# A change to a kernel

A Trainium2 kernel in raw Bass for eight cores. Each change is traced through the code before it is run; then its result is given, and at the end why.

## The inputs

From the reference program:

~~~python
kernel_name = 'mk_macaron_d1_jaxref_1024_f2a6c1'
def setup_inputs(seed: int = 0):
    np.random.seed(seed)
    _w = jnp.asarray
    def _L0_attn_setup():
        import jax, jax.numpy as jnp
        import numpy as np
        DIM = 1024
        HEADS = 16
        KDIM = DIM // 2
        VDIM = DIM
        DK = KDIM // HEADS
        DV = VDIM // HEADS
        LOW = 16
        NORMALIZER = 16.0
        EPS = 1e-05
        B, T = (2, 4096)
        def _gla_scan(q, k, v, gk):
            scale = DK ** (-0.5)
            def step(h, inp):
                qt, kt, vt, gt = inp
                h = h * jnp.exp(gt)[..., None] + kt[..., None] * vt[..., None, :]
                ot = jnp.einsum('bhk,bhkv->bhv', qt * scale, h)
                return (h, ot)
            h0 = jnp.zeros((q.shape[0], HEADS, DK, DV), q.dtype)
            xs = tuple((jnp.moveaxis(a, 1, 0) for a in (q, k, v, gk)))
            _, o = jax.lax.scan(step, h0, xs)
            return jnp.moveaxis(o, 0, 1)
        key = jax.random.key(seed)
        ks = jax.random.split(key, 9)
        def lin(k, sh, fan_in):
            return jax.random.normal(k, sh, jnp.float32) * fan_in ** (-0.5)
        return {'x': jax.random.normal(ks[0], (B, T, DIM), jnp.float32), 'Wq': lin(ks[1], (DIM, KDIM), DIM), 'Wk': lin(ks[2], (DIM, KDIM), DIM), 'Wv': lin(ks[3], (DIM, VDIM), DIM), 'Wgk1': lin(ks[4], (DIM, LOW), DIM), 'Wgk2': lin(ks[5], (LOW, KDIM), LOW), 'bgk2': jnp.zeros((KDIM,), jnp.float32), 'Wg': lin(ks[6], (DIM, VDIM), DIM), 'gnw': jnp.ones((DV,), jnp.float32), 'Wo': lin(ks[7], (VDIM, DIM), VDIM)}
    _L0_attn_in = _L0_attn_setup()
    def _L0_ffn_setup():
        import jax, jax.numpy as jnp
        import numpy as np
        INT8_MAX = 127.0
        def _absmax_scale(x, axes):
            amax = jnp.max(jnp.abs(x), axis=axes, keepdims=True)
            return jnp.maximum(amax, 1e-12) / INT8_MAX
        key = jax.random.key(seed)
        k1, k2 = jax.random.split(key)
        lhs = jax.random.normal(k1, (4, 8192, 1024), dtype=jnp.float32)
        rhs = jax.random.normal(k2, (1024, 1024), dtype=jnp.float32)
        return {'lhs': lhs, 'rhs': rhs}
    _L0_ffn_in = _L0_ffn_setup()
    _d = {
        "L0_attn_x": _L0_attn_in["x"],
        "L0_attn_Wq": _L0_attn_in["Wq"],
        "L0_attn_Wk": _L0_attn_in["Wk"],
        "L0_attn_Wv": _L0_attn_in["Wv"],
        "L0_attn_Wgk1": _L0_attn_in["Wgk1"],
        "L0_attn_Wgk2": _L0_attn_in["Wgk2"],
        "L0_attn_bgk2": _L0_attn_in["bgk2"],
        "L0_attn_Wg": _L0_attn_in["Wg"],
        "L0_attn_gnw": _L0_attn_in["gnw"],
        "L0_attn_Wo": _L0_attn_in["Wo"],
        "L0_ffn_rhs": _L0_ffn_in["rhs"],
    }
    _x0 = _d["L0_attn_x"]
    _d["L0_attn_x"] = jax.random.normal(jax.random.fold_in(jax.random.key(seed), 1), (1, 16384, 1024), dtype=_x0.dtype)
    del _x0
    return _d
~~~

## The kernel

This version passes the check below. Parts that the changes do not touch are left out, as marked.

~~~python
import contextlib
import numpy as np
import concourse.bass as bass
import concourse.mybir as mybir
from concourse.bass_utils import run_bass_kernel_spmd
F32 = mybir.dt.float32
BF16 = mybir.dt.bfloat16
I32 = mybir.dt.int32
AF = mybir.ActivationFunctionType
ALU = mybir.AluOpType
AX = mybir.AxisListType
D = 1024
H = 16
DK = 32
DV = 64
KD = 512
LOW = 16
EPS = 1e-5
SCALE = DK ** -0.5
NORM = 16.0
ROUND = 12582912.0
GMIN = -40.0
class Signal:
    def __init__(self, sem, keys):
        self.sem = sem
# ... lines 26 to 30 left out
def build_program(ntm=16, ntp=6):
    NP, NM = ntp // 2, ntm // 2
    NR = NP + NM
# ... lines 34 to 37 left out
    wk_d = nc.dram_tensor("wk", [D, KD], F32, kind="ExternalInput")
    wv_d = nc.dram_tensor("wv", [D, D], F32, kind="ExternalInput")
    wgk1_d = nc.dram_tensor("wgk1", [D, LOW], F32, kind="ExternalInput")
    wgk2_d = nc.dram_tensor("wgk2", [LOW, KD], F32, kind="ExternalInput")
    bgk2_d = nc.dram_tensor("bgk2", [KD], F32, kind="ExternalInput")
    wg_d = nc.dram_tensor("wg", [D, D], F32, kind="ExternalInput")
    gnw_d = nc.dram_tensor("gnw", [DV], F32, kind="ExternalInput")
    wo_d = nc.dram_tensor("wo", [D, D], F32, kind="ExternalInput")
    wf_d = nc.dram_tensor("wf", [D, D], F32, kind="ExternalInput")
    x2_d = nc.dram_tensor("x2s", [ntm * 128, D], F32)
    o_d = nc.dram_tensor("os", [ntm * 128, 2 * D], BF16)
# ... lines 49 to 51 left out
    sb = lambda name, cols, dt=F32: ctx.enter_context(nc.sbuf_tensor(name, [128, cols], dt))
    sem = lambda name: ctx.enter_context(nc.semaphore(name))
    WF = sb("WF", 8 * D, BF16)
    WQ = sb("WQ", 2 * 8 * KD, BF16)
    WK = sb("WK", 2 * 8 * KD, BF16)
    WV = sb("WV", 2 * 8 * D, BF16)
    WG = sb("WG", 2 * 8 * D, BF16)
    WG1 = sb("WG1", 8 * 2 * LOW, BF16)
    WG2 = sb("WG2", KD)
    BG = sb("BG", 4)
    GNP = sb("GNP", 1)
    ABC = sb("ABC", D)
# ... lines 64 to 70 stand in the diff
    SCR = sb("SCR", D)
    T1 = sb("T1", D, BF16)
    UQT = sb("UQT", 2 * D, BF16)
    UTH = sb("UTH", 8 * 256, BF16)
    UTL = sb("UTL", 8 * 256, BF16)
    ZS = sb("ZS", 256)
    BC = sb("BC", 4 * 256)
    EP = sb("EP", 4 * 256)
    QT = sb("QT", 4 * 256)
    KT = sb("KT", 4 * 256)
    KHN = sb("KHN", KD)
    VS = sb("VS", 2 * D)
    AM = sb("AM", 16 * 128)
    HS = sb("HS", 4 * DV)
    HBD = sb("HBD", 4 * 128)
    GS = sb("GS", 8 * 256)
    GT = sb("GT", 512)
    R0 = sb("R0", D)
    OFS = sb("OFS", 2 * D, BF16)
    BN = sb("BN", 24)
# ... lines 91 to 104 stand in the diff
    fronts = [(n, il) for n in range(NR) for il in range(2)]
    main = [(r, il) for r in range(NP, NR) for il in range(2)]
    halves = lambda keys: [k + (h,) for k in keys for h in range(2)]
    rounds = [(r,) for r in range(NR)]
# ... lines 109 to 112 left out
    def signal(name, keys):
        S[name] = Signal(sem(name), keys)
    for nm in ("t_uq", "t_u", "v_t1", "v_x2", "v_var2", "v_u", "v_ul", "a_uq", "a_istd2", "a_uh"):
        signal(nm, fronts)
    for nm in ("t_tk", "t_s", "v_h", "a_khn"):
        signal(nm, fronts[:-1])
    for nm in ("t_f1", "v_f1", "t_v", "a_v"):
        signal(nm, halves(fronts))
    for nm in ("t_z", "t_gk", "a_z", "a_abs", "a_l", "a_ep", "a_em", "v_m", "v_bc", "v_var", "a_istd"):
        signal(nm, rounds)
    for nm in ("t_q", "v_qt"):
        signal(nm, halves(mains))
    for nm in ("t_k", "v_kt"):
        signal(nm, halves(rounds))
# ... lines 127 to 157 stand in the diff
    def done(ins, name, *key):
        s = S[name]
# ... lines 160 to 165 stand in the diff
        return 3 if il == 0 else (4 if is_main(r) else 7)
    unit_bank, unit_free, unit_ends = {}, {}, []
    def plan_unit(key, end):
        unit_bank[key] = len(unit_ends) % 2
        unit_free[key] = unit_ends[-2] if len(unit_ends) > 1 else None
        unit_ends.append(end)
    def plan_f1(n, il):
        for h in range(2):
            plan_unit(("f", n, il, h), ("v_f1", n, il, h))
    def plan_v(r, il, h):
        plan_unit(("v", r, il, h), ("a_v", r, il, h))
# ... lines 177 to 183 stand in the diff
            for h in range(2):
# ... lines 185 to 197 left out
    for t in range(ntm):
# ... lines 199 to 235 stand in the diff
                ins = e.matmul(ps, UQT[:, il * D + dt * 128:il * D + (dt + 1) * 128],
                               WF[:, dt * D + h * 512:dt * D + (h + 1) * 512], start=(dt == 0), stop=(dt == 7))
            done(ins, "t_f1", n, il, h)
    def pe_u(e, n, il):
        e.wait_ge(*at("v_u", n, il))
        if n > NP:
# ... lines 242 to 250 stand in the diff
                              src[:, dt * 128:(dt + 1) * 128], IDF[:, :])
        done(ins, "t_u", n, il)
    def pe_v(e, r, il, h):
# ... lines 254 to 260 stand in the diff
            for dt in range(8):
                c = lo * 8 * D + dt * D + h * 512
                ins = e.matmul(ps, x[:, dt * 256 + il * 128:dt * 256 + (il + 1) * 128], WV[:, c:c + 512],
                               start=(n == 0), stop=(n == 23))
                n += 1
        done(ins, "t_v", r, il, h)
# ... lines 267 to 273 stand in the diff
                    dt = 4 * c + g
                    ins = e.matmul(bank(5)[g * 32:(g + 1) * 32, 0:256], WG1[:, dt * 32:(dt + 1) * 32],
                                   x[:, dt * 256:(dt + 1) * 256], start=(x is UTH and c == 0),
                                   stop=(x is UTL and c == 1), tile_position=(0, g * 32))
        done(ins, "t_z", r)
    def pe_gk(e, r):
        e.wait_ge(*at("a_z", r))
        if r > 0:
            e.wait_ge(*at("v_h", r - 1, 1))
# ... lines 283 to 286 left out
    def pe_qk(e, nm, w, r, u):
        ps = unit(e, nm, r, u)
        if nm == "k" and r == 0 and u == 0:
            e.wait_ge(*at("g_wk", 7))
        if nm == "q" and r == NP and u == 0:
            e.wait_ge(*at("g_lo", "wq", 7))
        for m in range(2):
            mc = 2 * u + m
            n = 0
            for lo, x in ((0, UTH), (0, UTL), (1, UTH)):
                for dt in range(8):
                    c = lo * 8 * KD + dt * KD + mc * 128
                    ins = e.matmul(ps[:, m * 256:(m + 1) * 256], w[:, c:c + 128], x[:, dt * 256:(dt + 1) * 256],
# ... lines 300 to 306 stand in the diff
            e.wait_ge(*at("g_lo", "wg", 7))
        for m in range(2):
            j = (2 * (u % 2) + m) * 2 + pr
            n = 0
            for lo, x in ((0, UTH), (0, UTL), (1, UTH)):
                for dt in range(8):
                    c = lo * 8 * D + dt * D + j * 128
# ... lines 314 to 326 stand in the diff
        done(ins, "t_tk", r, il)
    def pe_s(e, r, il):
# ... lines 329 to 331 left out
        if not is_main(r):
            if r > 0 and il == 0:
                e.wait_ge(*at("v_h", r - 1, 0))
        else:
            if il == 0 and r == NP:
                e.wait_ge(*at("v_h", r - 1, 1))
            if il == 1 and r + 1 < NR:
                e.wait_ge(*at("v_ul", r + 1, 0))
        for mc in range(4):
            for hh in range(4):
                h = mc * 4 + hh
                ins = e.matmul(bank(b)[hh * 32:(hh + 1) * 32, mc * DV:(mc + 1) * DV],
                               KHN[:, h * 32:(h + 1) * 32], VS[:, il * D + h * DV:il * D + (h + 1) * DV],
                               start=True, stop=True, tile_position=(0, hh * 32))
        done(ins, "t_s", r, il)
    def pe_a(e, r, il):
        e.wait_ge(*at("v_qt", r, 1))
# ... lines 349 to 355 stand in the diff
                cols = slice(mc * 256 + il * 128, mc * 256 + (il + 1) * 128)
                ins = e.matmul(bank(4 + hh)[:, mc * 128:(mc + 1) * 128], KT[rows, cols], QT[rows, cols],
                               start=True, stop=True, tile_position=(hh * 32, 0))
        done(ins, "t_a", r, il)
    def pe_o(e, r, il):
        e.wait_ge(*at("v_am", r, il))
        e.wait_ge(*at("a_v", r, il, 1))
        if il == 0:
            if r + 1 < NR:
                e.wait_ge(*at("a_khn", r, 1))
# ... lines 366 to 372 stand in the diff
                    h = mc * 4 + hh
                    e.matmul(bank(2 + pr)[par * 64:(par + 1) * 64, mc * 128:(mc + 1) * 128],
                             VS[:, il * D + h * DV:il * D + (h + 1) * DV],
# ... lines 376 to 378 left out
        for mc in range(4):
            for pr in range(2):
                rows = slice(pr * 64, (pr + 1) * 64)
                ins = e.matmul(bank(2 + pr)[:, mc * 128:(mc + 1) * 128], HBD[rows, mc * 128:(mc + 1) * 128],
                               QT[rows, mc * 256 + il * 128:mc * 256 + (il + 1) * 128],
                               start=False, stop=(mc == 3), tile_position=(pr * 64, 0), skip_group_check=True)
        done(ins, "t_o", r, il)
    def pe_ms(e, r, il):
        if il == 0:
# ... lines 388 to 406 stand in the diff
                for j in range(8):
                    b = xo + (j % 2) * 512 + (j // 2) * 128
                    c = lo * 8 * D + j * D + h * 512
                    ins = e.matmul(ps, OT[t % 4][:, b:b + 128], WV[:, c:c + 512], start=(n == 0), stop=(n == 23))
                    n += 1
# ... lines 412 to 417 stand in the diff
        done(ins, "t_uqb", t)
# ... lines 419 to 435 stand in the diff
            more = r + 1 < NR
            pe_v(e, r, 0, 0)
# ... lines 438 to 443 stand in the diff
            pe_v(e, r, 1, 1)
            if not is_main(r):
                pe_uq(e, r + 1, 0)
# ... lines 447 to 474 left out
            if more:
                pe_tk(e, r, 1)
# ... lines 477 to 491 stand in the diff
            if t <= ntm:
# ... lines 493 to 497 left out
    def dve_setup(e):
        e.memset(HS[:, :], 0.0)
        e.memset(KHN[:, 0:128], 1.0)
# ... lines 501 to 558 stand in the diff
        e.bn_stats(BN[:, il * 12:il * 12 + 6], src[:, 0:512])
        e.bn_stats(BN[:, il * 12 + 6:il * 12 + 12], src[:, 512:1024])
        e.drain()
        return e.bn_aggr(MV[:, 2 * il:2 * il + 2], BN[:, il * 12:il * 12 + 12])
    def dve_stats(e, n):
        for il in range(2):
            dst = (YB, SCR)[il]
# ... lines 566 to 585 left out
        for il in range(2):
            y = (YB, SCR)[il]
            e.tensor_scalar(y[:, :], y[:, :], AA[:, il:il + 1], ROUND, ALU.mult, op1=ALU.add)
    def dve_magic(e, n, il):
        if il == 1:
            e.wait_ge(*at("t_uq", n, 0))
        elif n > 0:
            e.wait_ge(*at("t_uq", n - 1, 1))
        e.drain()
        done(e.tensor_scalar(T1[:, :], (YB, SCR)[il][:, :], -ROUND, None, ALU.add), "v_t1", n, il)
# ... lines 596 to 602 stand in the diff
        ins = e.scalar_tensor_tensor(row(il), R0[:, :], SL[:, il:il + 1], row(il), ALU.mult, ALU.add)
# ... lines 604 to 611 left out
    def dve_ul(e, n, il):
        e.wait_ge(*at("a_uh", n, il))
        cols = lambda u: u[:, :].rearrange("p (c x) -> p c x", x=256)[:, :, il * 128:(il + 1) * 128]
        ps = PS[2 + il][:, :].rearrange("p (c x) -> p c x", x=128)
        done(e.tensor_tensor(cols(UTL), ps, cols(UTH), ALU.subtract), "v_ul", n, il)
# ... lines 617 to 650 left out
    def dve_h(e, r, il):
# ... lines 652 to 657 left out
        hs = HS[:, :].rearrange("p (c x) -> p c x", x=DV)
        last = EP[:, :].rearrange("p (c x) -> p c x", x=256)[:, :, il * 128 + 127:il * 128 + 128]
        done(e.tensor_tensor(hs, hs, last.broadcast_to([128, 4, DV]), ALU.mult), "v_h", r, il)
# ... lines 661 to 664 left out
    def dve_gs(e, r, u):
# ... lines 666 to 688 stand in the diff
            ps = bank(h) if t % 2 == 0 else bank(6 + h)
            done(e.tensor_tensor(x[:, c], x[:, c], ps, ALU.add), "v_x3", t, h)
# ... lines 691 to 718 left out
            done(e.tensor_tensor(R0[:, c], bank(2 + h), ABC[:, c], ALU.mult), "v_f2", t, h)
        e.drain()
        done(e.scalar_tensor_tensor(x, R0[:, :], STB[:, 8 + t % 4:9 + t % 4], x, ALU.mult, ALU.add), "v_y", t)
    def vector_body(e):
        dve_setup(e)
        for il in range(2):
            dve_apply(e, 0, il)
        for il in range(2):
# ... lines 727 to 737 stand in the diff
                dve_magic(e, r + 1, 0)
            if r > NP:
# ... lines 740 to 771 left out
            dve_gs(e, r, 1)
# ... lines 773 to 787 stand in the diff
            if t < ntm:
# ... lines 789 to 791 left out
    def act_istd(e, n):
        e.wait_ge(*at("v_var", n))
        e.activation(LNV, MV[:, 1:4:2], AF.Ln, bias=EPS)
        e.drain()
        done(e.activation(IST, LNV, AF.Exp, scale=-0.5), "a_istd", n)
# ... lines 797 to 801 left out
    def act_uq(e, n, il):
        e.wait_ge(*at("t_uq", n, il))
        done(e.copy(UQT[:, il * D:(il + 1) * D], bank(6 + il).bitcast(BF16)), "a_uq", n, il)
    def act_uh(e, n, il):
        e.wait_ge(*at("t_u", n, il))
        done(e.copy(UTH[:, :].rearrange("p (c x) -> p c x", x=256)[:, :, il * 128:(il + 1) * 128],
                    PS[2 + il][:, :].rearrange("p (c x) -> p c x", x=128)), "a_uh", n, il)
# ... lines 809 to 845 left out
    def act_sq(e, r, il):
# ... lines 847 to 849 left out
        e.drain()
# ... lines 851 to 864 stand in the diff
        n = (r - NP) * 2 + il
        e.wait_ge(*((d_o, 16 * n) if n > 0 else (d_gwo, 32 * 8)))
        done(e.copy(OFS[:, 0:D], R0[:, :]), "a_ofh", r, il)
    def act_istdb(e, t):
        e.wait_ge(*at("v_varb", t))
        i = t % 2
        e.activation(STB[:, 4 + i:5 + i], MV[:, 2 * i + 1:2 * i + 2], AF.Ln, bias=EPS)
        e.drain()
        done(e.activation(STB[:, 2 + i:3 + i], STB[:, 4 + i:5 + i], AF.Exp, scale=-0.5), "a_istdb", t)
# ... lines 874 to 907 stand in the diff
            act_uh(e, 0, il)
        for r in range(NR):
            more = r + 1 < NR
            act_v(e, r, 0, 0)
            if r > NP:
                act_rs(e, r - 1, 1)
# ... lines 914 to 919 stand in the diff
            act_v(e, r, 1, 0)
# ... lines 921 to 943 left out
            act_g(e, r, 2)
# ... lines 945 to 959 stand in the diff
                act_istdb(e, t)
            if t <= ntm:
                act_uqb(e, t - 1)
    def gpsimd_body(e):
        e.iota(ST[:, 1:2].bitcast(I32), [[0, 1]], channel_multiplier=1)
# ... lines 965 to 979 stand in the diff
            w, c = todo[i]
            ncol = KD if w == "wq" else D
            if i >= 4:
                e.wait_ge(*at("g_lo", *todo[i - 4]))
            e.dma_start(STG[i % 4][:, 0:ncol], dram[w][c * 128:(c + 1) * 128, :]).then_inc(d_gst[i % 4], 16)
        for i in range(3):
            load(i)
        for i, (w, c) in enumerate(todo):
# ... lines 988 to 998 left out
            else:
                dst = WQ if w == "wq" else WG
# ... lines 1001 to 1009 left out
        for r in range(NP - 1, NR):
            for il in range(2):
                if (r, il) == (NP - 1, 0) or (r, il) == (NR - 1, 1):
                    continue
                e.wait_ge(*at("v_h", r, il))
                if is_main(r):
                    e.wait_ge(*at("t_o", r, il))
                src = HS[:, :].rearrange("p (c x) -> p c x", x=DV)
                dst = HBD[:, :].rearrange("p (c y x) -> p c y x", y=2, x=DV)
# ... lines 1019 to 1021 left out
    def x_load(e, n, il):
        if n > 0:
            e.wait_ge(*at("v_u", n - 1, il))
            if is_main(n - 1):
                e.wait_ge(d_x2[il], 16 * (n - NP))
        e.dma_start(row(il), x_d[(2 * n + il) * 128:(2 * n + il + 1) * 128, :]).then_inc(d_x[il], 16)
    def x_spill(e, n, il):
        t = (n - NP) * 2 + il
        e.wait_ge(*at("v_x2", n, il))
        e.dma_start(x2_d[t * 128:(t + 1) * 128, :], row(il)).then_inc(d_x2[il], 16)
    def o_store(e, r, il):
# ... lines 1033 to 1058 stand in the diff
                    x_spill(e, n, il)
            if n + 1 < NR:
# ... lines 1061 to 1065 left out
        e.wait_ge(*at("t_v", NR - 1, 1, 1))
        e.wait_ge(d_gwo, 32 * 8)
        for c in range(8):
            e.dma_start(WV[:, c * D:(c + 1) * D], woh_d[c * 128:(c + 1) * 128, :]).then_inc(d_wo, 16)
# ... lines 1070 to 1083 stand in the diff
        block.tensor(tensor_body)
# ... lines 1085 to 1092 left out
def kernel(L0_attn_x, L0_attn_Wq, L0_attn_Wk, L0_attn_Wv, L0_attn_Wgk1,
# ... lines 1094 to 1102 left out
    ws = {
# ... lines 1104 to 1107 left out
    ws = {k: np.ascontiguousarray(np.asarray(v, dtype=np.float32))
          for k, v in ws.items()}
# ... lines 1110 to 1116 left out
~~~

## The check

Each version is built for the chip and then run in the instruction-level simulator with its race detector on. The run must end, and the outputs must be finite and agree with the reference within bounds. A version can fail by a data race, a semaphore race, a deadlock, NaN or inf, wrong values, a read of memory that it has not written, or a refusal by the build. The simulator fills memory that was never written with NaN and refuses most reads of bytes that still belong to an earlier tile. The race detector takes semaphore waits and drains, with what follows from them, as order. Queue order serves between TensorE's matmuls and transposes, except in the row-tile case below; on another engine it does not order a compute instruction's write after an earlier compute instruction's read, whatever the distance. It also counts as data races, when nothing orders them, two engines on one PSUM bank and 32-partition quadrant, reads included; two matmuls from different row tiles of one tiling mode into one bank and quadrant; and two Pool instructions in which different Q7 cores both read or both write the same 16 partitions, the cores being counted from each operand's start partition. A wait on an engine's compute instruction covers its earlier compute instructions. Most reads of SBUF or PSUM bytes last written under another tensor's name are refused, padding included.

## Change 1, to the kernel above

~~~diff
--- before.py
+++ after.py
@@ -64,7 +64,8 @@
     IDF = sb("IDF", 128)
     IDB = sb("IDB", 128, BF16)
     MASK = sb("MASK", 128, BF16)
-    ONESB = sb("ONESB", 128)
+    MEAN = sb("MEAN", 32)
+    BACK = sb("BACK", 128)
     PAR = sb("PAR", 2)
     XS = sb("XS", 2 * D)
     YB = sb("YB", D)
@@ -91,14 +92,16 @@
     MV = sb("MV", 4)
     ST = sb("ST", 16)
     STB = sb("STB", 16)
+    AMC = sb("AMC", 64)
     AMX8, RS8, SL8 = sb("AMX8", 8), sb("RS8", 8), sb("SL8", 8)
     PS = [ctx.enter_context(nc.psum_tensor(f"PS{i}", [128, 1024], F32)) for i in range(4)]
     def bank(i, n=1):
         return PS[i // 2][:, (i % 2) * 512:(i % 2 + n) * 512]
     WFS = WG[:, :].bitcast(F32)
-    WKS = WQ[:, :].bitcast(F32)
     STG = [AM[:, 0:D], AM[:, D:2 * D], GS[:, 0:D], GS[:, D:2 * D]]
-    ABX, DG = KT, QT
+    WVS = STG + [WQ[:, c * 2 * D:(c + 1) * 2 * D].bitcast(F32) for c in range(4)]
+    WKS = [STG[c // 2][:, (c % 2) * KD:(c % 2 + 1) * KD] for c in range(8)]
+    DG, DGS = QT, VS
     W1S = BC[:, 0:8 * LOW]
     OT = [WQ[:, i * 2 * D:(i + 1) * 2 * D] for i in range(4)]
     X2 = [WK[:, i * 2 * D:(i + 1) * 2 * D].bitcast(F32) for i in range(4)]
@@ -127,31 +130,38 @@
     for nm in ("t_a", "t_o", "v_am", "a_ofh", "v_ofl"):
         signal(nm, main)
     signal("g_hbd", [(NP - 1, 1)] + main[:-1])
-    for nm in ("a_sq", "t_ms", "a_ms", "a_rs", "v_of"):
+    for nm in ("a_sq", "a_rb", "v_or", "v_of"):
         signal(nm, halves(main))
+    for nm in ("t_ms", "a_rs", "t_rb"):
+        signal(nm, main)
     for nm in ("t_g", "a_g", "v_gc", "a_sg"):
         signal(nm, units)
     for nm in ("t_wo", "v_x3", "t_f2", "v_f2"):
         signal(nm, halves(tiles))
     for nm in ("v_varb", "a_istdb", "v_t1b", "t_uqb", "a_uqb", "v_y"):
         signal(nm, tiles)
-    for nm in ("g_const", "v_const", "t_abt", "v_dg", "t_bc", "a_rsb", "v_wf"):
+    for nm in ("g_const", "v_const", "v_w1", "v_sl", "v_dg", "t_rsb", "a_dgs", "t_abc", "a_abc"):
         signal(nm, [()])
     chunks8 = [(c,) for c in range(8)]
-    for nm in ("a_wvh", "v_wvl", "g_wkh", "g_wk", "v_wfm"):
+    A_ROUND = (0, 2, 4, 6)
+    for nm in ("a_wvh", "g_wvl", "g_wkh", "g_wk", "v_wfm"):
         signal(nm, chunks8)
+    signal("t_wft", chunks8)
+    signal("v_wft", chunks8)
+    signal("a_wfm", [(c,) for c in A_ROUND])
+    signal("a_wfr", [(c,) for c in A_ROUND])
+    signal("v_wfr", [(c,) for c in range(8) if c not in A_ROUND])
     signal("g_hi", [(w, c) for w in ("wq", "wg", "wo") for c in range(8)])
     signal("g_lo", [(w, c) for w in ("wq", "wg", "wo") for c in range(8)])
     signal("g_sc", chunks8)
-    signal("a_abw", chunks8)
-    signal("v_abw", chunks8[1:])
     d_x, d_x2 = [sem("d_x0"), sem("d_x1")], [sem("d_x20"), sem("d_x21")]
     d_wf = [sem(f"d_wf{c}") for c in range(8)]
     d_wk = [sem(f"d_wk{c}") for c in range(2)]
-    d_st = [sem(f"d_st{c}") for c in range(4)]
+    d_wv = [sem(f"d_wv{c}") for c in range(8)]
     d_gst = [sem(f"d_gst{c}") for c in range(4)]
     d_small, d_gwo, d_wo, d_o = sem("d_small"), sem("d_gwo"), sem("d_wo"), sem("d_o")
-    d_b = [sem(f"d_b{i}") for i in range(4)]
+    d_bo = [sem(f"d_bo{i}") for i in range(4)]
+    d_bx = [sem(f"d_bx{i}") for i in range(4)]
     d_y = [sem(f"d_y{i}") for i in range(4)]
     def at(name, *key):
         return S[name].sem, S[name].when[key]
@@ -160,6 +170,8 @@
         s.passed += 1
         assert s.when[key] == s.passed, (name, key)
         ins.then_inc(s.sem, 1)
+    def ms_bank(r, il):
+        return 4 if (r, il) == main[-1] else 6
     def is_main(r):
         return r >= NP
     def state_bank(r, il):
@@ -177,7 +189,6 @@
     def plan_k(r, u):
         plan_unit(("k", r, u), ("v_kt", r, u))
     plan_f1(0, 0)
-    plan_f1(0, 1)
     for r in range(NR):
         more = r + 1 < NR
         for il in range(2):
@@ -199,37 +210,51 @@
         if t % 2 == 0:
             for h in range(2):
                 plan_unit(("w", t, h), ("v_x3", t, h))
+    def f1_bank(n, il, h):
+        return bank(2 + h) if (n, il) == (0, 1) else bank(unit_bank["f", n, il, h])
     def unit(e, *key):
         if unit_free[key] is not None:
             e.wait_ge(*at(*unit_free[key]))
         return bank(unit_bank[key])
     def pe_setup(e):
         e.wait_ge(*at("v_const"))
-        e.wait_ge(*at("v_abw", 7))
-        for j in range(8):
-            ins = e.transpose(bank(4 + j // 4)[:, (j % 4) * 128:(j % 4 + 1) * 128],
-                              ABX[:, j * 128:(j + 1) * 128], IDF[:, :])
-        done(ins, "t_abt")
+        for c in range(8):
+            e.wait_ge(d_wf[c], 16)
+            if c >= 2:
+                e.wait_ge(*at("v_wft", c - 2))
+            for j in range(8):
+                ins = e.transpose(bank(2 * (c % 2) + j // 4)[:, (j % 4) * 128:(j % 4 + 1) * 128],
+                                  WFS[:, c * D + j * 128:c * D + (j + 1) * 128], IDF[:, :])
+            done(ins, "t_wft", c)
         e.wait_ge(*at("v_dg"))
-        for i, src in enumerate((DG, ABX)):
-            for h in range(2):
-                ins = e.matmul(bank(4 + 2 * i + h), KHN[:, 0:128], src[:, h * 512:(h + 1) * 512],
-                               start=True, stop=True)
-        done(ins, "t_bc")
+        for h in range(2):
+            ins = e.matmul(bank(4 + h), KHN[:, 0:128], DG[:, h * 512:(h + 1) * 512], start=True, stop=True)
+        done(ins, "t_rsb")
+        pe_uq(e, 0, 0)
+        pe_uq(e, 0, 1)
+        e.wait_ge(*at("a_dgs"))
+        e.wait_ge(*at("a_uq", 0, 1))
+        for h in range(2):
+            ins = e.matmul(bank(6 + h), KHN[:, 0:128], DGS[:, h * 512:(h + 1) * 512], start=True, stop=True)
+        done(ins, "t_abc")
+        for dt in range(8):
+            e.wait_ge(*at("a_wfr" if dt in A_ROUND else "v_wfr", dt))
+            for il in range(2):
+                for h in range(2):
+                    ins = e.matmul(f1_bank(0, il, h), UQT[:, il * D + dt * 128:il * D + (dt + 1) * 128],
+                                   WF[:, dt * D + h * 512:dt * D + (h + 1) * 512], start=(dt == 0), stop=(dt == 7))
+                    if dt == 7:
+                        done(ins, "t_f1", 0, il, h)
     def pe_uq(e, n, il):
         e.wait_ge(*at("v_t1", n, il))
         if n > NP + 1:
-            e.wait_ge(*at("a_ms", n - 2, 1, 1))
-        elif n == 0:
-            e.wait_ge(*at("a_rsb"))
+            e.wait_ge(*at("a_rb", n - 2, 1, 1))
         for dt in range(8):
             ins = e.transpose(bank(6 + il).bitcast(BF16)[:, dt * 128:(dt + 1) * 128],
                               T1[:, dt * 128:(dt + 1) * 128], IDB[:, :])
         done(ins, "t_uq", n, il)
     def pe_f1(e, n, il):
         e.wait_ge(*at("a_uq", n, il))
-        if n == 0:
-            e.wait_ge(*at("v_wf"))
         for h in range(2):
             ps = unit(e, "f", n, il, h)
             for dt in range(8):
@@ -242,9 +267,9 @@
             if il == 0:
                 e.wait_ge(*at("v_am", n - 1, 1))
             else:
-                e.wait_ge(*at("a_ms", n - 1, 0, 1))
-        elif n > 0 and il == 1:
-            e.wait_ge(*at("v_h", n - 1, 1))
+                e.wait_ge(*at("a_rb", n - 1, 0, 1))
+        elif il == 1:
+            e.wait_ge(*(at("v_h", n - 1, 1) if n > 0 else at("a_abc")))
         src = (YB, SCR)[il]
         for dt in range(8):
             ins = e.transpose(bank(4 + 2 * il + dt // 4)[:, (dt % 4) * 128:(dt % 4 + 1) * 128],
@@ -254,7 +279,7 @@
         if h == 0:
             e.wait_ge(*at("v_ul", r, il))
         if r == 0 and il + h == 0:
-            e.wait_ge(*at("v_wvl", 7))
+            e.wait_ge(*at("g_wvl", 7))
         ps = unit(e, "v", r, il, h)
         n = 0
         for x, lo in ((UTH, 0), (UTH, 1), (UTL, 0)):
@@ -267,7 +292,7 @@
     def pe_z(e, r):
         e.wait_ge(*at("v_ul", r, 1))
         if r == 0:
-            e.wait_ge(*at("v_const"))
+            e.wait_ge(*at("v_w1"))
         for x in (UTH, UTL):
             for c in range(2):
                 for g in range(4):
@@ -300,7 +325,7 @@
                                    start=(n == 0), stop=(n == 23))
                     n += 1
         done(ins, "t_" + nm, r, u)
-    def pe_g(e, r, u, between=None):
+    def pe_g(e, r, u, between=()):
         pr = u // 2
         ps = unit(e, "g", r, u)
         if r == NP and u == 0:
@@ -314,13 +339,14 @@
                     ins = e.matmul(ps[:, m * 256:(m + 1) * 256], WG[:, c:c + 128], x[:, dt * 256:(dt + 1) * 256],
                                    start=(n == 0), stop=(n == 23))
                     n += 1
-            if m == 0 and between is not None:
-                between()
+                    for k, other in between:
+                        if k == 24 * m + n:
+                            other()
         done(ins, "t_g", r, u)
     def pe_tk(e, r, il):
         e.wait_ge(*at("v_kt", r, 1))
         if r > NP and il == 0:
-            e.wait_ge(*at("v_of", r - 1, 1, 1))
+            e.wait_ge(*at("v_or", r - 1, 1, 1))
         for mc in range(4):
             ins = e.transpose(bank(2)[:, mc * 128:(mc + 1) * 128],
                               KT[:, mc * 256 + il * 128:mc * 256 + (il + 1) * 128], IDF[:, :])
@@ -349,7 +375,7 @@
         if il == 0:
             e.wait_ge(*at("v_m", r))
             if r + 1 == NR:
-                e.wait_ge(*at("a_ms", r - 1, 1, 1))
+                e.wait_ge(*at("a_rb", r - 1, 1, 1))
         for mc in range(4):
             for hh in range(4):
                 rows = slice(hh * 32, (hh + 1) * 32)
@@ -366,7 +392,7 @@
             e.wait_ge(*at("v_h", r, 0))
         for pr in range(2):
             if il == 1:
-                e.wait_ge(*at("v_of", r, 0, pr))
+                e.wait_ge(*at("v_or", r, 0, pr))
             for mc in range(4):
                 for par in range(2):
                     hh = pr * 2 + par
@@ -388,19 +414,28 @@
             e.wait_ge(*at("v_am", r, 1))
         elif r + 1 < NR:
             e.wait_ge(*at("v_ul", r + 1, 1))
-        for pr in range(2):
-            e.wait_ge(*at("a_sq", r, il, pr))
-            ins = e.matmul(bank(6 + pr), ONESB[:, :], R0[:, pr * 512:(pr + 1) * 512], start=True, stop=True)
-            done(ins, "t_ms", r, il, pr)
-    def pe_wo(e, t):
-        e.wait_ge(d_b[t % 4], 32 * (t // 4 + 1))
+        for g in range(4):
+            if g % 2 == 0:
+                e.wait_ge(*at("a_sq", r, il, g // 2))
+            ins = e.matmul(bank(ms_bank(r, il))[g * 32:(g + 1) * 32, 0:256], MEAN[:, :], R0[:, g * 256:(g + 1) * 256],
+                           start=True, stop=True, tile_position=(0, g * 32))
+        done(ins, "t_ms", r, il)
+    def pe_rb(e, r, il):
+        e.wait_ge(*at("a_rs", r, il))
+        for g in range(4):
+            rows = slice(g * 32, (g + 1) * 32)
+            ins = e.matmul(bank(ms_bank(r, il) + g // 2)[:, (g % 2) * 256:(g % 2 + 1) * 256], BACK[rows, :],
+                           ZS[rows, :], start=True, stop=True, tile_position=(g * 32, 0))
+        done(ins, "t_rb", r, il)
+    def pe_wo(e, t, hs=(0, 1)):
+        e.wait_ge(d_bo[t % 4], 16 * (t // 4 + 1))
         if t == 0:
             e.wait_ge(d_wo, 32 * 8)
-        for h in range(2):
+        for h in hs:
             if t % 2 == 0:
                 ps = unit(e, "w", t, h)
             else:
-                e.wait_ge(*(at("v_x3", t - 2, h) if t > 2 else at("a_ms", NR - 1, 1, h)))
+                e.wait_ge(*(at("v_x3", t - 2, h) if t > 2 else at("a_rb", NR - 1, 0, 1)))
                 ps = bank(6 + h)
             n = 0
             for xo, lo in ((0, 0), (0, 1), (D, 0)):
@@ -412,6 +447,8 @@
             done(ins, "t_wo", t, h)
     def pe_uqb(e, t):
         e.wait_ge(*at("v_t1b", t))
+        if t < 2:
+            e.wait_ge(*at("a_rb", NR - 1, 1, 1))
         for dt in range(8):
             ins = e.transpose(bank(4 + t % 2).bitcast(BF16)[:, dt * 128:(dt + 1) * 128],
                               T1[:, dt * 128:(dt + 1) * 128], IDB[:, :])
@@ -419,17 +456,13 @@
     def pe_f2(e, t):
         e.wait_ge(*at("a_uqb", t))
         for h in range(2):
-            e.wait_ge(*(at("v_f2", t - 1, h) if t > 0 else at("v_of", NR - 1, 1, h)))
+            e.wait_ge(*(at("v_f2", t - 1, h) if t > 0 else at("v_or", NR - 1, 1, h)))
             for dt in range(8):
                 ins = e.matmul(bank(2 + h), UQT[:, (t % 2) * D + dt * 128:(t % 2) * D + (dt + 1) * 128],
                                WF[:, dt * D + h * 512:dt * D + (h + 1) * 512], start=(dt == 0), stop=(dt == 7))
             done(ins, "t_f2", t, h)
     def tensor_body(e):
         pe_setup(e)
-        for il in range(2):
-            pe_uq(e, 0, il)
-        for il in range(2):
-            pe_f1(e, 0, il)
         for il in range(2):
             pe_u(e, 0, il)
         for r in range(NR):
@@ -438,6 +471,8 @@
             if r > NP:
                 pe_ms(e, r - 1, 1)
             pe_v(e, r, 0, 1)
+            if r > NP:
+                pe_rb(e, r - 1, 1)
             pe_z(e, r)
             pe_v(e, r, 1, 0)
             pe_gk(e, r)
@@ -477,15 +512,17 @@
             pe_g(e, r, 2)
             pe_o(e, r, 0)
             pe_a(e, r, 1)
-            pe_g(e, r, 3, between=lambda: pe_ms(e, r, 0))
+            pe_g(e, r, 3, between=((24, lambda: pe_ms(e, r, 0)), (40, lambda: pe_rb(e, r, 0))))
             if more:
                 for il in range(2):
                     pe_u(e, r + 1, il)
             pe_o(e, r, 1)
             if more:
                 pe_s(e, r, 1)
-        pe_wo(e, 0)
+        pe_wo(e, 0, (0,))
         pe_ms(e, NR - 1, 1)
+        pe_wo(e, 0, (1,))
+        pe_rb(e, NR - 1, 1)
         for t in range(1, ntm + 2):
             if t < ntm:
                 pe_wo(e, t)
@@ -501,58 +538,50 @@
         for i in range(4):
             for c in range(2):
                 e.memset(PAR[i * 32:(i + 1) * 32, c:c + 1], 1.0 if i % 2 == c else 0.0)
-        for i in range(2):
-            for c in range(2):
-                e.memset(ONESB[i * 64:(i + 1) * 64, c * 64:(c + 1) * 64], 1.0 / DV if i == c else 0.0)
+        e.memset(MEAN[:, :], 0.0)
         e.wait_ge(*at("g_const"))
         colf, pidx = DG[:, 0:128].bitcast(I32), ST[:, 0:1]
         e.tensor_copy(pidx, ST[:, 1:2].bitcast(I32))
         e.drain()
         e.tensor_scalar(MASK[:, :], colf, pidx, None, ALU.is_ge)
         e.tensor_scalar(IDF[:, :], colf, pidx, None, ALU.is_equal)
-        e.tensor_scalar(IDB[:, :], colf, pidx, None, ALU.is_equal)
-        e.wait_ge(d_small, 16 * 22)
-        w1 = WG1[:, :].rearrange("p (c x) -> p c x", x=2 * LOW)
-        src = W1S.rearrange("p (c x) -> p c x", x=LOW)
-        e.tensor_copy(w1[:, :, 0:LOW], src)
-        e.drain()
-        done(e.tensor_tensor(w1[:, :, LOW:2 * LOW], src, w1[:, :, 0:LOW], ALU.subtract), "v_const")
+        done(e.tensor_scalar(IDB[:, :], colf, pidx, None, ALU.is_equal), "v_const")
+        for c in range(2):
+            e.memset(MEAN[c * 64:(c + 1) * 64, c:c + 1], 1.0 / DV)
+            for i in range(4):
+                rows = slice(i * 32, (i + 1) * 32)
+                e.tensor_copy(BACK[rows, c * 64:(c + 1) * 64],
+                              IDF[rows, i * 32 + c:i * 32 + c + 1].broadcast_to([32, 64]))
         dve_stats(e, 0)
-        for c in range(1, 8):
-            e.wait_ge(*at("a_abw", c))
-            if c > 1:
-                e.wait_ge(*at("v_abw", c - 1))
-            done(e.tensor_tensor(ABX[:, :], ABX[:, :], VS[:, (c % 2) * D:(c % 2 + 1) * D], ALU.max), "v_abw", c)
+        for c in range(8):
+            e.wait_ge(*at("t_wft", c))
+            done(e.tensor_reduce(AMC[:, c * 8:(c + 1) * 8], PS[c % 2][:, :].rearrange("p (n x) -> p n x", x=128),
+                                 AX.X, ALU.max, apply_absolute_value=True), "v_wft", c)
+        e.drain()
+        e.tensor_reduce(AMX8[:, :], AMC[:, :].rearrange("p (c n) -> p n c", n=8), AX.X, ALU.max)
+        e.drain()
+        e.tensor_scalar(SL8[:, :], AMX8[:, :], 1e-12, 1.0 / 127.0, ALU.max, op1=ALU.mult)
+        e.drain()
+        e.reciprocal(RS8[:, :], SL8[:, :])
+        done(e.tensor_scalar(AMX8[:, :], SL8[:, :], 0.5, None, ALU.mult), "v_sl")
+        e.drain()
+        done(e.tensor_tensor(DG[:, :].rearrange("p (j x) -> p j x", x=128),
+                             IDF[:, :].unsqueeze(1).broadcast_to([128, 8, 128]),
+                             RS8[:, :].unsqueeze(2).broadcast_to([128, 8, 128]), ALU.mult), "v_dg")
         dve_scales(e, 0)
-        e.wait_ge(*at("t_abt"))
-        e.drain()
-        e.tensor_reduce(AMX8[:, :], PS[2][:, :].rearrange("p (n x) -> p n x", x=128), AX.X, ALU.max,
-                        apply_absolute_value=True)
-        e.drain()
-        e.tensor_scalar(SL8[:, :], AMX8[:, :], 1e-12, 1.0 / 127.0, ALU.max, op1=ALU.mult)
-        e.drain()
-        e.reciprocal(RS8[:, :], SL8[:, :])
-        e.tensor_scalar(AMX8[:, :], SL8[:, :], 0.5, None, ALU.mult)
-        e.drain()
-        for j in range(8):
-            e.tensor_scalar(DG[:, j * 128:(j + 1) * 128], IDF[:, :], RS8[:, j:j + 1], None, ALU.mult)
-            ins = e.tensor_scalar(ABX[:, j * 128:(j + 1) * 128], IDF[:, :], AMX8[:, j:j + 1], None, ALU.mult)
-        done(ins, "v_dg")
         dve_magic(e, 0, 0)
-        e.wait_ge(*at("a_rsb"))
-        for c in range(8):
-            done(e.tensor_tensor(WFS[:, c * D:(c + 1) * D], WFS[:, c * D:(c + 1) * D], R0[:, :], ALU.mult),
-                 "v_wfm", c)
-        dve_magic(e, 0, 1)
-        for c in range(8):
-            e.wait_ge(*at("v_wfm", c))
-            ins = e.tensor_scalar(WF[:, c * D:(c + 1) * D], WFS[:, c * D:(c + 1) * D], ROUND, -ROUND,
-                                  ALU.add, op1=ALU.add)
-        done(ins, "v_wf")
-        for c in range(8):
-            e.wait_ge(*at("a_wvh", c))
-            done(e.tensor_tensor(WV[:, (8 + c) * D:(9 + c) * D], STG[c % 4], WV[:, c * D:(c + 1) * D],
-                                 ALU.subtract), "v_wvl", c)
+        e.wait_ge(*at("t_rsb"))
+        for c, back in ((0, None), (1, None), (2, 1), (3, None), (4, 3), (5, None), (6, 5), (7, None), (None, 7)):
+            if c == 2:
+                dve_magic(e, 0, 1)
+            if c is not None:
+                ws = WFS[:, c * D:(c + 1) * D]
+                done(e.tensor_tensor(ws, ws, PS[2][:, :], ALU.mult), "v_wfm", c)
+            if back is not None:
+                e.wait_ge(*at("v_wfm", back))
+                done(e.tensor_scalar(WF[:, back * D:(back + 1) * D], WFS[:, back * D:(back + 1) * D], ROUND, -ROUND,
+                                     ALU.add, op1=ALU.add), "v_wfr", back)
+        e.wait_ge(*at("a_abc"))
     def row(il):
         return XS[:, il * D:(il + 1) * D]
     def bn(e, src, il):
@@ -596,7 +625,7 @@
     def dve_apply(e, n, il):
         for h in range(2):
             e.wait_ge(*at("t_f1", n, il, h))
-            ps = bank(unit_bank["f", n, il, h])
+            ps = f1_bank(n, il, h)
             done(e.tensor_tensor(R0[:, h * 512:(h + 1) * 512], ps, ABC[:, h * 512:(h + 1) * 512], ALU.mult),
                  "v_f1", n, il, h)
         e.drain()
@@ -666,23 +695,23 @@
         e.wait_ge(*at("a_sg", r, u))
         g = GS[:, u * 512:(u + 1) * 512]
         e.tensor_tensor(g, g, GT[:, :], ALU.mult)
+    def dve_or(e, r, il):
+        for pr in range(2):
+            e.wait_ge(*at("a_rb", r, il, pr))
+            rs = R0[:, pr * 512:(pr + 1) * 512]
+            done(e.tensor_tensor(rs, rs, bank(2 + pr), ALU.mult), "v_or", r, il, pr)
     def dve_of(e, r, il):
         gs = GS[:, :].rearrange("p (j i t) -> p j i t", i=2, t=128)
+        e.drain()
         for pr in range(2):
-            if pr == 1 and il == 0:
-                dve_gs(e, r, 3)
-            e.wait_ge(*at("a_rs", r, il, pr))
-            e.drain()
-            rs = R0[:, pr * 512:(pr + 1) * 512]
-            e.tensor_tensor(rs.rearrange("p (j t) -> p j t", t=128), rs.rearrange("p (j t) -> p j t", t=128),
-                            gs[:, pr * 4:(pr + 1) * 4, il, :], ALU.mult)
-            e.drain()
-            done(e.tensor_tensor(rs, rs, bank(2 + pr), ALU.mult), "v_of", r, il, pr)
+            rs = R0[:, pr * 512:(pr + 1) * 512].rearrange("p (j t) -> p j t", t=128)
+            done(e.tensor_tensor(rs, rs, gs[:, pr * 4:(pr + 1) * 4, il, :], ALU.mult), "v_of", r, il, pr)
     def dve_ofl(e, r, il):
         e.wait_ge(*at("a_ofh", r, il))
         done(e.tensor_tensor(OFS[:, D:2 * D], R0[:, :], OFS[:, 0:D], ALU.subtract), "v_ofl", r, il)
     def dve_x3(e, t):
         x, y = X2[t % 4], (YB, SCR)[t % 2]
+        e.wait_ge(d_bx[t % 4], 16 * (t // 4 + 1))
         for h in range(2):
             e.wait_ge(*at("t_wo", t, h))
             c = slice(h * 512, (h + 1) * 512)
@@ -727,11 +756,18 @@
             dve_u(e, 0, il)
         for il in range(2):
             dve_ul(e, 0, il)
+        e.wait_ge(d_small, 16 * 22)
+        w1 = WG1[:, :].rearrange("p (c x) -> p c x", x=2 * LOW)
+        src = W1S.rearrange("p (c x) -> p c x", x=LOW)
+        e.tensor_copy(w1[:, :, 0:LOW], src)
+        e.drain()
+        done(e.tensor_tensor(w1[:, :, LOW:2 * LOW], src, w1[:, :, 0:LOW], ALU.subtract), "v_w1")
         for r in range(NR):
             more = r + 1 < NR
             if more:
                 dve_stats(e, r + 1)
             if r > NP:
+                dve_or(e, r - 1, 1)
                 dve_of(e, r - 1, 1)
             if more:
                 dve_scales(e, r + 1)
@@ -773,15 +809,19 @@
             dve_gc(e, r, 2)
             dve_gs(e, r, 2)
             dve_am(e, r, 1)
+            dve_or(e, r, 0)
             dve_gc(e, r, 3)
+            if more:
+                dve_ul(e, r + 1, 0)
+            dve_gs(e, r, 3)
             dve_of(e, r, 0)
             if more:
-                for il in range(2):
-                    dve_ul(e, r + 1, il)
+                dve_ul(e, r + 1, 1)
             dve_ofl(e, r, 0)
             if more:
                 dve_h(e, r, 1)
         dve_x3(e, 0)
+        dve_or(e, NR - 1, 1)
         dve_of(e, NR - 1, 1)
         dve_ofl(e, NR - 1, 1)
         for t in range(1, ntm + 2):
@@ -851,14 +891,14 @@
         for pr in range(2):
             done(e.activation(R0[:, pr * 512:(pr + 1) * 512], bank(2 + pr), AF.Square), "a_sq", r, il, pr)
     def act_rs(e, r, il):
+        e.wait_ge(*at("t_ms", r, il))
+        e.activation(ZS[:, :], bank(ms_bank(r, il))[:, 0:256], AF.Ln, bias=EPS)
+        e.drain()
+        done(e.activation(ZS[:, :], ZS[:, :], AF.Exp, scale=-0.5), "a_rs", r, il)
+    def act_rb(e, r, il):
+        e.wait_ge(*at("t_rb", r, il))
         for pr in range(2):
-            e.wait_ge(*at("t_ms", r, il, pr))
-            rs = R0[:, pr * 512:(pr + 1) * 512]
-            done(e.activation(rs, bank(6 + pr), AF.Ln, bias=EPS), "a_ms", r, il, pr)
-        e.drain()
-        for pr in range(2):
-            rs = R0[:, pr * 512:(pr + 1) * 512]
-            done(e.activation(rs, rs, AF.Exp, scale=-0.5), "a_rs", r, il, pr)
+            done(e.copy(R0[:, pr * 512:(pr + 1) * 512], bank(ms_bank(r, il) + pr)), "a_rb", r, il, pr)
     def act_ofh(e, r, il):
         for pr in range(2):
             e.wait_ge(*at("v_of", r, il, pr))
@@ -874,34 +914,35 @@
     def act_uqb(e, t):
         e.wait_ge(*at("t_uqb", t))
         done(e.copy(UQT[:, (t % 2) * D:(t % 2 + 1) * D], bank(4 + t % 2).bitcast(BF16)), "a_uqb", t)
+    def act_wvh(e, c):
+        e.wait_ge(d_wv[c], 16)
+        done(e.copy(WV[:, c * D:(c + 1) * D], WVS[c]), "a_wvh", c)
     def act_setup(e):
-        for c in range(8):
-            e.dma_start(W1S[:, c * LOW:(c + 1) * LOW], wgk1_d[c * 128:(c + 1) * 128, :]).then_inc(d_small, 16)
-        for c in range(8):
-            e.dma_start(WG2[c * LOW:(c + 1) * LOW, :], wgk2_d[:, :]).then_inc(d_small, 16)
+        for il in range(2):
+            x_load(e, 0, il)
+        act_istd(e, 0)
         for c in range(4):
-            e.dma_start(BG[:, c:c + 1], bgk2_d[c * 128:(c + 1) * 128].rearrange(
-                "(p o) -> p o", o=1)).then_inc(d_small, 16)
-        for h in range(2):
-            e.dma_start(GNP[h * 64:(h + 1) * 64, 0:1], gnw_d[:].rearrange("(p o) -> p o", o=1)).then_inc(
-                d_small, 16)
-        act_istd(e, 0)
-        for c in range(8):
-            e.wait_ge(d_wf[c], 16)
-            if c > 2:
-                e.wait_ge(*at("v_abw", c - 2))
-            dst = VS[:, (c % 2) * D:(c % 2 + 1) * D] if c > 0 else ABX[:, :]
-            done(e.activation(dst, WFS[:, c * D:(c + 1) * D], AF.Abs), "a_abw", c)
-        e.wait_ge(*at("t_bc"))
-        e.copy(R0[:, :], PS[2][:, :])
-        done(e.copy(ABC[:, :], PS[3][:, :]), "a_rsb")
-        for c in range(8):
-            e.wait_ge(d_st[c % 4], 16 * (c // 4 + 1))
-            done(e.copy(WV[:, c * D:(c + 1) * D], STG[c % 4]), "a_wvh", c)
+            act_wvh(e, c)
+        e.wait_ge(*at("v_sl"))
+        for j in range(8):
+            ins = e.activation(DGS[:, j * 128:(j + 1) * 128], IDF[:, :], AF.Identity, scale=AMX8[:, j:j + 1])
+        done(ins, "a_dgs")
+        act_uq(e, 0, 0)
+        act_uq(e, 0, 1)
+        for i, c in enumerate(A_ROUND):
+            ws = WFS[:, c * D:(c + 1) * D]
+            e.wait_ge(*at("v_wfm", c))
+            done(e.activation(ws, ws, AF.Copy, bias=ROUND), "a_wfm", c)
+            if i == 0:
+                e.wait_ge(*at("t_abc"))
+                done(e.copy(ABC[:, :], PS[3][:, :]), "a_abc")
+            else:
+                act_wvh(e, 3 + i)
+            e.wait_ge(*at("a_wfm", c))
+            done(e.activation(WF[:, c * D:(c + 1) * D], ws, AF.Copy, bias=-ROUND), "a_wfr", c)
+        act_wvh(e, 7)
     def scalar_body(e):
         act_setup(e)
-        for il in range(2):
-            act_uq(e, 0, il)
         for il in range(2):
             act_istd2(e, 0, il)
         for il in range(2):
@@ -914,6 +955,8 @@
             if more:
                 act_istd(e, r + 1)
             act_v(e, r, 0, 1)
+            if r > NP:
+                act_rb(e, r - 1, 1)
             act_z(e, r)
             if r > NP:
                 act_ofh(e, r - 1, 1)
@@ -945,15 +988,18 @@
             act_sg(e, r, 2)
             act_sq(e, r, 0)
             act_rs(e, r, 0)
+            act_rb(e, r, 0)
             act_g(e, r, 3)
+            if more:
+                act_uh(e, r + 1, 0)
             act_sg(e, r, 3)
             if more:
-                for il in range(2):
-                    act_uh(e, r + 1, il)
+                act_uh(e, r + 1, 1)
             act_ofh(e, r, 0)
             act_sq(e, r, 1)
         act_istdb(e, 0)
         act_rs(e, NR - 1, 1)
+        act_rb(e, NR - 1, 1)
         act_ofh(e, NR - 1, 1)
         for t in range(1, ntm + 2):
             if t < ntm:
@@ -965,15 +1011,19 @@
         e.iota(DG[:, 0:128].bitcast(I32), [[1, 128]], channel_multiplier=0)
         done(e.drain(), "g_const")
         for c in range(8):
+            e.wait_ge(*at("a_wvh", c))
+            done(e.tensor_tensor(WV[:, (8 + c) * D:(9 + c) * D], WVS[c], WV[:, c * D:(c + 1) * D],
+                                 ALU.subtract), "g_wvl", c)
+        for c in range(8):
             e.wait_ge(d_wk[c // 4], 16 * 4)
-            done(e.tensor_copy(WK[:, c * KD:(c + 1) * KD], WKS[:, c * KD:(c + 1) * KD]), "g_wkh", c)
+            done(e.tensor_copy(WK[:, c * KD:(c + 1) * KD], WKS[c]), "g_wkh", c)
         for c in range(8):
             e.wait_ge(*at("g_wkh", c))
-            done(e.tensor_tensor(WK[:, (8 + c) * KD:(9 + c) * KD], WKS[:, c * KD:(c + 1) * KD],
-                                 WK[:, c * KD:(c + 1) * KD], ALU.subtract), "g_wk", c)
+            done(e.tensor_tensor(WK[:, (8 + c) * KD:(9 + c) * KD], WKS[c], WK[:, c * KD:(c + 1) * KD],
+                                 ALU.subtract), "g_wk", c)
         e.wait_ge(*at("g_wk", 7))
-        e.wait_ge(*at("v_wvl", 7))
-        e.wait_ge(*at("v_wf"))
+        e.wait_ge(*at("v_wfr", 7))
+        e.wait_ge(*at("a_wfr", A_ROUND[-1]))
         todo = [(w, c) for w in ("wq", "wg", "wo") for c in range(8)]
         dram = {"wq": wq_d, "wg": wg_d, "wo": wo_d}
         def load(i):
@@ -1033,26 +1083,35 @@
         t = (r - NP) * 2 + il
         e.wait_ge(*at("v_ofl", r, il))
         e.dma_start(o_d[t * 128:(t + 1) * 128, :], OFS[:, :]).then_inc(d_o, 16)
-    def b_load(e, t):
-        s = t % 4
+    def b_load_o(e, t):
         if t >= 4:
             e.wait_ge(*at("t_wo", t - 4, 1))
-            e.wait_ge(d_y[s], 16 * (t // 4))
         e.wait_ge(d_o, 16 * (t + 1))
+        e.dma_start(OT[t % 4], o_d[t * 128:(t + 1) * 128, :]).then_inc(d_bo[t % 4], 16)
+    def b_load_x(e, t):
+        if t >= 4:
+            e.wait_ge(d_y[t % 4], 16 * (t // 4))
         e.wait_ge(d_x2[t % 2], 16 * (t // 2 + 1))
-        e.dma_start(OT[s], o_d[t * 128:(t + 1) * 128, :]).then_inc(d_b[s], 16)
-        e.dma_start(X2[s], x2_d[t * 128:(t + 1) * 128, :]).then_inc(d_b[s], 16)
+        e.dma_start(X2[t % 4], x2_d[t * 128:(t + 1) * 128, :]).then_inc(d_bx[t % 4], 16)
     def sync_body(e):
-        for il in range(2):
-            x_load(e, 0, il)
         for c in range(8):
             e.dma_start(WFS[:, c * D:(c + 1) * D], wf_d[c * 128:(c + 1) * 128, :]).then_inc(d_wf[c], 16)
         for c in range(8):
-            e.dma_start(WKS[:, c * KD:(c + 1) * KD], wk_d[c * 128:(c + 1) * 128, :]).then_inc(d_wk[c // 4], 16)
+            e.dma_start(WVS[c], wv_d[c * 128:(c + 1) * 128, :]).then_inc(d_wv[c], 16)
         for c in range(8):
-            if c >= 4:
-                e.wait_ge(*at("v_wvl", c - 4))
-            e.dma_start(STG[c % 4], wv_d[c * 128:(c + 1) * 128, :]).then_inc(d_st[c % 4], 16)
+            e.dma_start(W1S[:, c * LOW:(c + 1) * LOW], wgk1_d[c * 128:(c + 1) * 128, :]).then_inc(d_small, 16)
+        for c in range(8):
+            e.dma_start(WG2[c * LOW:(c + 1) * LOW, :], wgk2_d[:, :]).then_inc(d_small, 16)
+        for c in range(4):
+            e.dma_start(BG[:, c:c + 1], bgk2_d[c * 128:(c + 1) * 128].rearrange(
+                "(p o) -> p o", o=1)).then_inc(d_small, 16)
+        for h in range(2):
+            e.dma_start(GNP[h * 64:(h + 1) * 64, 0:1], gnw_d[:].rearrange("(p o) -> p o", o=1)).then_inc(
+                d_small, 16)
+        for c in range(8):
+            if c % 2 == 0:
+                e.wait_ge(*at("g_wvl", c // 2))
+            e.dma_start(WKS[c], wk_d[c * 128:(c + 1) * 128, :]).then_inc(d_wk[c // 4], 16)
         for n in range(NR):
             if is_main(n):
                 for il in range(2):
@@ -1070,14 +1129,17 @@
             e.dma_start(WV[:, (8 + c) * D:(9 + c) * D], wol_d[c * 128:(c + 1) * 128, :]).then_inc(d_wo, 16)
         e.wait_ge(*at("t_k", NR - 1, 1))
         for t in range(4):
-            b_load(e, t)
+            b_load_o(e, t)
+            b_load_x(e, t)
         for il in range(2):
             o_store(e, NR - 1, il)
         for t in range(ntm):
+            if t + 4 < ntm:
+                b_load_o(e, t + 4)
             e.wait_ge(*at("v_y", t))
             e.dma_start(y_d[t * 128:(t + 1) * 128, :], X2[t % 4]).then_inc(d_y[t % 4], 16)
             if t + 4 < ntm:
-                b_load(e, t + 4)
+                b_load_x(e, t + 4)
         for s in range(4):
             e.wait_ge(d_y[s], 16 * (ntm // 4))
     with nc.Block("all") as block:
~~~

### Trace

1. The diff in order.
 - Buffers: ONESB goes. MEAN [128,32], BACK [128,128] and AMC [128,64] come, about 0.4 KiB net. WKS moves into STG, WVS covers STG and four WQ pieces, and DGS is VS.
 - Signals: t_ms and a_rs become one per (r,il). v_or, a_rb and t_rb are new, as are the setup names (v_sl, t_rsb, a_dgs, t_abc, a_abc, t_wft, v_wft, a_wfm, a_wfr, v_wfr, g_wvl, v_w1). DMA semaphores become d_wv, d_bo, d_bx.
 - Plan: `ms_bank` is 4 for the last main tile, else 6. `plan_f1(0, 1)` goes and f1 (0,1) uses banks 2 and 3.
 - PE: setup transposes WFS into banks 0 to 3 and does the row-scale and ABC matmuls and the first f1. pe_ms becomes four column tiles, pe_rb is new, and the waits of pe_uq, pe_u, pe_v, pe_z, pe_tk, pe_a, pe_o, pe_wo, pe_uqb and pe_f2 move.
 - DVE: setup is rewritten, dve_or is split from dve_of, v_w1 is later, and dve_x3 waits on d_bx.
 - ACT: act_rs works in ZS, act_rb is new, and setup rounds half of WF.
 - Pool and SP: g_wvl goes on Pool; loads are reordered and b_load is split.

2. WFS transposes. Chunk 0 goes to banks 0 and 1, chunk 1 to 2 and 3, and chunk 2 waits `v_wft` 0 before banks 0 and 1. Chunk 7 waits v_wft 5. DVE reads PS[c % 2], the same pair. Do later f1 matmuls into banks 0 to 3 meet the reads of chunks 6 and 7? PE waits v_dg first, which follows v_wft 7 on DVE. Closed.

3. Scale chain. AMC is written by eight reduces, then a drain, AMX8, drain, SL8, drain, RS8 and the halved AMX8 with v_sl, drain, DG. The rewrite of AMX8 follows its reader across a drain. ACT waits v_sl before reading AMX8 into DGS, and IDF's writer is earlier on DVE than v_sl. DG, the iota buffer, is rewritten after drains. These accesses are ordered.

4. Could setup deadlock? ACT: four act_wvh (DMA only), v_sl, a_dgs, then act_uq(0,0). DVE: v_dg, dve_magic(0,0), wait t_rsb, chunks 0 and 1, then dve_magic(0,1), which waits t_uq(0,0). PE gives t_rsb, then t_uq(0,0), then t_uq(0,1) after v_t1(0,1). ACT then copies bank 7, PE does t_abc into banks 6 and 7, and ACT gives a_abc between a_wfm 0 and a_wfr 0. DVE waits a_abc only after v_wfr 7. No cycle appears.

5. Rounding split. For c=0, DVE gives v_wfm 0, ACT adds ROUND in place, waits its own a_wfm 0, and subtracts. For c=3, DVE multiplies chunk 4 first, then waits v_wfm 3 and writes WF. Signal keys 1,3,5,7 and 0,2,4,6 match the `done` order. PE picks a_wfr or v_wfr by dt. Pool waits v_wfr 7 and a_wfr 6 before reusing staging. Closed.

6. Staging. Pool g_wvl c waits a_wvh c, so both copies of WV exist. SP waits g_wvl c//2 at even c before WKS lands: c=2 goes into STG[1] after g_wvl 1. WQ's four WVS pieces are read by g_wvl 4 to 7 before g_wk 7, which precedes the todo loads. Closed.

7. dve_setup's new copies. `e.tensor_scalar(IDF[:, :], ...)` is followed by IDB with v_const, one memset of MEAN, then `e.tensor_copy(BACK[rows, ...], IDF[rows, ...])`. Does a drain or wait stand between the IDF write and this read? The last drain is before MASK; the next comes later. Nothing orders the read by semaphore or drain. The Trainium skill (VectorE) says that the pipeline flush does not make a same-engine read-after-write safe, though it found one intervening op enough on the chip for the cases measured. The check counts drains and waits, so this pair is a candidate race. The MEAN memset to zero, by contrast, precedes the drain after pidx, so its second memset is ordered.

8. pe_ms. Four matmuls with K=128, M=32 go to partitions 32g of `bank(ms_bank(r, il))[..., 0:256]` at tile_position (0, 32g). They are column tiles of one row position in different quadrants, so they do not meet. MEAN has 1/64 in two columns and zeros elsewhere, so all 32 rows of each quadrant are written and Ln of EPS stays finite. Closed.

9. ZS. act_rs writes Ln, drains, and writes Exp in place. In a middle round, PE reads ZS in pe_rb(r-1,1) and act_rb waits t_rb before act_z writes ZS again. Closed.

10. pe_rb. `rows = slice(g * 32, (g + 1) * 32)`, output `bank(ms_bank(r, il) + g // 2)[:, (g % 2) * 256:...]`, `tile_position=(g * 32, 0)`. With base 6:
 - g=0: row tile 0, bank 6, columns 0 to 255, partitions 0 to 127.
 - g=1: row tile 32, bank 6, columns 256 to 511, partitions 0 to 127.
 - g=2: row tile 64, bank 7, columns 0 to 255.
 - g=3: row tile 96, bank 7, columns 256 to 511.
 Do g=0 and g=1 count as ordered by PE's queue? The only wait is `a_rs` ahead of the loop; no wait stands between the matmuls. They have the same 32-row tiling mode, different row tiles, one bank and all four quadrants. The Trainium skill (PSUM) states that different row tiles may not access one bank at the same time, that software must synchronise them, and that this raises PSUM_COLLISION; disjoint columns do not help. The neighbouring code differs: pe_a gives row tile hh bank 4+hh, and pe_o's HBD gives row half pr bank 2+pr. Here two row tiles share a bank on every call: g=0 with g=1, and g=2 with g=3.

11. Remaining places. dve_or waits a_rb, and dve_of drains before reading R0. In the tail, base 4 keeps the last tile's ms and rb in banks 4 and 5, and pe_uqb with t<2 waits a_rb(NR-1,1,1). b_load_x waits d_y and dve_x3 waits d_bx. No fault was found in these.

12. Weighing. The unordered IDF read in setup comes first in program order and the pe_rb bank conflict occurs on every schedule that reaches a main round. Both are unordered accesses that the check counts as data races. The forecast is a data race, most firmly the PSUM conflict between row tiles in pe_rb.

Verdict before the run: it fails with a data race (chance of passing: 4 in 100).

### Result

The version failed with a data race.

~~~text
RaceCondition: Single-core race (core 0)
READ(IDF) without proper synchronization with prior op WRITE(IDF) which is DVE instruction #14, but this READ is only synchronized with DVE instructions through #12.
Prior Instruction I-8507 : DVE TensorScalarPtr out=[dt.float32@IDF_set:[[128, 128], [1, 128]]] in=[dt.int32@QT_set:[[1024, 128], [1, 128]], dt.float32@ST_set:[[16, 128], [1, 1]]] op0=AluOpType.is_equal reverse0=False op1=AluOpType.bypass reverse1=False apply_transpose=False is_tensor_scalar_addr=False is_scalar_tensor_tensor=False is_tensor_tensor_scan=False negate_second_output=False 
Current Instruction I-8510 : DVE TensorCopy out=[dt.float32@BACK_set:[[128, 32], [1, 64]]] in=[dt.float32@IDF_set:[[128, 32], [0, 64]]] 
~~~

## Trying a fix

Step 7 found the reported fault: DVE #14 writes `IDF`, the `BACK` copy reads it, and order reaches only #12. A drain supplies it. Step 10's `pe_rb` conflict can be removed by keeping each bank to one row tile: a two-block `BACK` lets 64-row halves supply banks `base` and `base + 1` respectively.

~~~diff
--- before.py
+++ after.py
@@ -66,5 +66,5 @@
     MASK = sb("MASK", 128, BF16)
     MEAN = sb("MEAN", 32)
-    BACK = sb("BACK", 128)
+    BACK = sb("BACK", 256)
     PAR = sb("PAR", 2)
     XS = sb("XS", 2 * D)
@@ -424,7 +424,8 @@
         e.wait_ge(*at("a_rs", r, il))
         for g in range(4):
-            rows = slice(g * 32, (g + 1) * 32)
-            ins = e.matmul(bank(ms_bank(r, il) + g // 2)[:, (g % 2) * 256:(g % 2 + 1) * 256], BACK[rows, :],
-                           ZS[rows, :], start=True, stop=True, tile_position=(g * 32, 0))
+            rows = slice((g // 2) * 64, (g // 2 + 1) * 64)
+            ins = e.matmul(bank(ms_bank(r, il) + g // 2)[:, (g % 2) * 256:(g % 2 + 1) * 256],
+                           BACK[rows, (g % 2) * 128:(g % 2 + 1) * 128],
+                           ZS[rows, :], start=True, stop=True, tile_position=((g // 2) * 64, 0))
         done(ins, "t_rb", r, il)
     def pe_wo(e, t, hs=(0, 1)):
@@ -547,10 +548,12 @@
         e.tensor_scalar(IDF[:, :], colf, pidx, None, ALU.is_equal)
         done(e.tensor_scalar(IDB[:, :], colf, pidx, None, ALU.is_equal), "v_const")
+        e.drain()
         for c in range(2):
             e.memset(MEAN[c * 64:(c + 1) * 64, c:c + 1], 1.0 / DV)
             for i in range(4):
-                rows = slice(i * 32, (i + 1) * 32)
-                e.tensor_copy(BACK[rows, c * 64:(c + 1) * 64],
-                              IDF[rows, i * 32 + c:i * 32 + c + 1].broadcast_to([32, 64]))
+                rows = slice((i // 2) * 64, (i // 2 + 1) * 64)
+                col = (i % 2) * 128 + c * 64
+                e.tensor_copy(BACK[rows, col:col + 64],
+                              IDF[rows, i * 32 + c:i * 32 + c + 1].broadcast_to([64, 64]))
         dve_stats(e, 0)
         for c in range(8):
~~~

The drain orders the IDF write before all eight copies. In `pe_rb`, row tile 0 now writes only the base bank and row tile 64 only the next. Each stationary block has ones in two rows of its half and zeros elsewhere, while ZS is finite in all rows. BACK grows by 512 bytes per partition; the printed buffers total about 207.2 KiB, close to 208. The main risks are that space and an ordering fault in setup hidden so far. Chance of passing: 69 in 100.

The patched version passed the check.

The run confirms that the two edits together pass, but tests neither alone, and the patched version was not run on a chip. The drain cures the reported fault, and the 64-row tiles take away the bank conflict that step 10 found. The patch gives up 512 bytes per partition and the split into four row tiles: each pair in a bank now shares one. The printed lines show no other place to mend.

## Why change 1 failed

The deciding rule comes from the stated check: on DVE a write and a later read of it need a wait or a drain between them. In the passing kernel the DVE reads of IDF that built DG and ABX came after several drains.

The Trainium skill (VectorE) measured stale same-engine reads between consecutive ops and says that one intervening DVE op removes them. Two intervene here, so harm on a chip is unlikely, though it was not run.

The bank conflict has its own rule in the check: matmuls from different row tiles of one tiling mode may not meet in one bank and quadrant when nothing orders them. The kernel before the change had no `pe_rb`, and its `pe_ms` used all 128 rows with no row tiles. The failing run stopped before any main round, so it did not report this pair. On a chip such pairs raise an error at four or more fp32 columns per matmul.

The trace in hindsight. The forecast of a data race was right. Step 7 decided it: it named the IDF write, the BACK copy and the missing drain, which the message confirms.

Step 12 put its weight on a fault that the run did not reach: "most firmly the PSUM conflict between row tiles in pe_rb". The setup read lacks its drain on every schedule and comes before any main round, so it is the one reported.

Step 9 rested on the body of `act_z`, which is left out. The failing run neither confirms nor refutes step 10. The patched version passed with that conflict already removed, so no run tested it alone, but the printed rule and lines bear the step out.

To carry over. When code on an engine other than TensorE gains a read of a buffer that the same engine wrote earlier, look for a drain or a wait between that write and the read, since intervening instructions alone do not count for this check.
